# A change to a kernel

A Trainium2 kernel in raw Bass. Each change is traced through the code before it is run; then its result is given, and at the end why.

## The inputs

From the reference program:

~~~python
kernel_name = 'mk_gnn_ffn_d1_gnn_r8_961ee9'
~~~

The reference program's inputs, by name, type and shape:

~~~text
x: float32 [6250, 768]
src: int32 [100000]
dst: int32 [100000]
L0_gnn_W1: float32 [768, 768]
L0_gnn_b1: float32 [768]
L0_gnn_W2: float32 [768, 768]
L0_gnn_b2: float32 [768]
L0_ffn_phi: float32 [768, 32, 32]
L0_ffn_scale: float32 [1]
L0_ffn_w1: float32 [32, 768, 384]
L0_ffn_b1: float32 [32, 384]
L0_ffn_w2: float32 [32, 384, 768]
L0_ffn_b2: float32 [32, 768]
~~~

## The kernel

This version passes the check below. Parts that the changes do not touch are left out, as marked.

~~~python
from contextlib import ExitStack
import concourse.bass as bass
from concourse import mybir
F32 = mybir.dt.float32
F16 = mybir.dt.float16
I32 = mybir.dt.int32
ALU = mybir.AluOpType
ACT = mybir.ActivationFunctionType
AX_X = mybir.AxisListType.X
P = 128
N = 6250
D = 768
E = 100000
DC = D // P
NBR = (N + P - 1) // P
NB = 50
# ... lines 17 to 20 left out
CT = 17
CW = 18
NT = NBR * CT
ACCS = 4
# ... lines 25 to 31 left out
K = NX * NS
H = 384
HC = H // P
KC = K // P
GB = 3
G = P // NS
# ... lines 38 to 45 left out
def wait(eng, sem, value):
    if isinstance(value, int) and value <= 0:
        return
    eng.wait_ge(sem, value)
# ... lines 50 to 65 left out
class Chain:
    def __init__(self, eng, sem):
        self.eng, self.sem, self.n, self.base = eng, sem, 0, 0
    def at(self, base):
        self.base, self.n = base, 0
    def __call__(self, ins):
        self.n += 1
        ins.then_inc(self.sem, 1)
        self.eng.wait_ge(self.sem, self.base + self.n)
def gnn_ffn(nc, x, src, dst, W1, b1, W2, b2, phi, scale, w1, eb1, w2, eb2, out):
    src_pad = nc.dram_tensor("src_pad", (QC * P, P), I32).ap()
# ... lines 77 to 83 stand in the diff
    cw_dram = nc.dram_tensor("cw_dram", (NBR * P, 2 * K), F16).ap()
    with ExitStack() as top:
        def sb(name, shape, dt):
            return top.enter_context(nc.sbuf_tensor(name, shape, dt))
        ident16 = sb("ident16", [P, P], F16)
        valid = sb("valid", [P, NB], F32)
        iota_x = sb("iota_x", [P, P, CW], F16)
        dloc = sb("dloc", [P, NT + CW - CT], F16)
        idx = sb("idx", [P, NT], I32)
        tab = sb("tab", [1, 4 * NBR], I32)
        dinv = sb("dinv", [P, NBR], F32)
        dinv_as = sb("dinv_as", [P, NBR], F32)
        dinv_s2 = sb("dinv_s2", [P, NBR], F32)
# ... lines 97 to 102 stand in the diff
        w1_second = xs[:, DC * K:DC * K + G * DC * H].rearrange("p (g c h) -> p g c h", g=G, c=DC)
        phi_mem, rows_mem = phi_mem.bitcast(F16), rows_mem.bitcast(F16)
        sems = phase_semaphores(nc, top)
        w_in = [nc.alloc_semaphore(f"w_in{q}") for q in range(2)]
        sems.extend(w_in)
        prepare(nc, x, src, dst, src_pad, dst_pad, tab_dram, xs[:, :].rearrange("p (b d) -> p b d", b=NBR), dloc, idx, tab, dinv, dinv_as,
                lnf, lnb, valid, ident16, iota_x, table1, W1, W2, w_in)
        w1_in = [nc.alloc_semaphore(f"w1_in{q}") for q in range(2 * G)]
        w2_in = [nc.alloc_semaphore(f"w2_in{q}") for q in range(G)]
        sems.extend(w1_in + w2_in)
        w1_first = rows_mem[:, 0:2 * G * DC * H].bitcast(F32).rearrange("p (g c h) -> p g c h", g=G, c=DC)
        w2_place = sums_mem[:, :].rearrange("p (g c d) -> p g c d", g=G, c=HC)
        with ExitStack() as mid:
            phi_h = phi_mem[:, 0:DC * K].rearrange("p (c k) -> p c k", c=DC)
            phi_l = phi_mem[:, DC * K:2 * DC * K].rearrange("p (c k) -> p c k", c=DC)
            brow2 = mid.enter_context(nc.sbuf_tensor("brow2", [P, D], F32))
            scl = mid.enter_context(nc.sbuf_tensor("scl", [P, 1], F32))
            with ExitStack() as conv:
                def sbc(name, shape, dt):
                    return conv.enter_context(nc.sbuf_tensor(name, shape, dt))
                Ws = sbc("Ws", [P, 4 * DC * D], F16)
# ... lines 124 to 135 stand in the diff
def prepare(nc, x, src, dst, src_pad, dst_pad, tab_dram, acc, dloc, idx, tab, dinv, dinv_as,
            lnf, lnb, valid, ident16, iota_x, table1, W1, W2, w_in):
    with ExitStack() as ctx:
        sems = phase_semaphores(nc, ctx)
        def sem(name):
            sems.append(nc.alloc_semaphore(name))
            return sems[-1]
        def sb(name, shape, dt):
            return ctx.enter_context(nc.sbuf_tensor(name, shape, dt))
        def ps(name, shape, dt):
            return ctx.enter_context(nc.psum_tensor(name, shape, dt))
# ... lines 147 to 150 left out
        XCH = 7
        NCH = NBR // XCH
# ... lines 153 to 161 left out
        ones32 = sb("ones32", [P, P], F32)
# ... lines 163 to 172 left out
        same, before = (m.rearrange("p (n q) -> p n q", q=QC) for m in pieces(early[:, P * QC + 3 * P:], (NB * QC, NB * QC)))
# ... lines 174 to 261 left out
        x_in = [sem(f"x_in{c}") for c in range(NCH)]
# ... lines 263 to 309 left out
        with nc.Block() as block:
            @block.sync
            def _(sp):
# ... lines 313 to 323 left out
                for b in range(NBR):
                    sp.wait_ge(row_hi, b + 1)
                    sp.wait_ge(row_lo, b + 1)
                    sp.dma_start(table1[b * P:(b + 1) * P, :], stage[:, b % TR, :]).then_inc(stored[b % TR], 16)
                    at = b - (WB + DC - 1)
                    if at >= 0 and at % 2 == 0 and at // 2 < 2 * DC:
                        half, c = divmod(at // 2, DC)
                        sp.dma_start(acc[:, half * WB + c, :], (W1, W2)[half][c * P:(c + 1) * P, :]).then_inc(w_in[half], 16)
# ... lines 332 to 334 left out
                    if b == 28 + 4:
# ... lines 336 to 339 left out
                        sp.dma_start(row[:, :, 2:3], of_bins[:, :, CT - 1, 2:3], allow_slow_non_contiguous=True).then_inc(tab_in, 16)
# ... lines 341 to 344 left out
            def _(pool):
                pool.iota(iota_j[:, :], [[1, P]], base=0, channel_multiplier=0, allow_small_or_imprecise_dtypes=True).then_inc(iotas, 1)
                pool.iota(diff[:, :], [[1, P]], base=0, channel_multiplier=-1, allow_small_or_imprecise_dtypes=True).then_inc(iotas, 1)
                pool.iota(node[:, :], [[P, NB]], base=0, channel_multiplier=1, allow_small_or_imprecise_dtypes=True).then_inc(iotas, 1)
                pool.iota(slot[:, :], [[P, QC]], base=0, channel_multiplier=1, allow_small_or_imprecise_dtypes=True).then_inc(iotas, 1)
                pool.iota(b_num[:, :], [[CT, NBR - 1]], base=CT, channel_multiplier=0, allow_small_or_imprecise_dtypes=True).then_inc(iotas, 1)
                pool.iota(b_id[:, :], [[1, NBR]], base=0, channel_multiplier=0, allow_small_or_imprecise_dtypes=True).then_inc(iotas, 1)
                pool.wait_ge(dst_out, 16)
                pool.wait_ge(bounds_ready, 1)
                pool.indirect_dma_start(out=rows_b[0:NB, :], out_offset=None, in_=dst_pad,
                                        in_offset=bass.IndirectOffsetOnAxis(ap=row_bi[0:NB, 0:1], axis=0)).then_inc(bounds_in, 16)
                pool.wait_ge(rows_ready, 1)
                for b in range(NBR):
                    if b % XCH == 0:
                        wait(pool, counted, b // XCH - 1)
                    pool.indirect_dma_start(out=near[:, b % NEAR, :], out_offset=None, in_=dst_pad,
                                            in_offset=bass.IndirectOffsetOnAxis(ap=row_i[:, b:b + 1], axis=0)).then_inc(near_in[b // XCH % 2], 16)
                pool.wait_ge(steps_ready, 1)
                pool.wait_ge(src_out, 16)
                for q in range(QC):
                    for raw, pad in ((raw_src, src_pad), (raw_dst, dst_pad)):
                        pool.indirect_dma_start(out=raw[:, q, :], out_offset=None, in_=pad,
                                                in_offset=bass.IndirectOffsetOnAxis(ap=tk_i[:, q:q + 1], axis=0)).then_inc(tiles_in, 16)
            @block.scalar
            def _(act):
                def x_sum(c, n):
                    k, b = n_act(c) + n, c * XCH + n
                    if n == 0:
                        act.wait_ge(x_in[c], x_whole(c))
# ... lines 374 to 376 left out
                def x_mean(c):
                    at = c * XCH
                    act.wait_ge(totals, n_act(c + 1))
                    nc.scalar.activation(nmean[:, at:at + BY_ACT[c]], total[:, at:at + BY_ACT[c]], ACT.Copy, scale=-1.0 / D).then_inc(means, 1)
# ... lines 381 to 387 left out
                def roots(c):
                    act.wait_ge(deg_done, c + 1)
                    nc.scalar.activation(dinv[:, chunk(c)], psT[:, 512 + c * XCH:512 + (c + 1) * XCH], ACT.Sqrt).then_inc(rooted, 1)
                    act.wait_ge(var_ready, c + 1)
                    nc.scalar.activation(rstd[:, chunk(c)], rstd[:, chunk(c)], ACT.Sqrt).then_inc(std_ready, 1)
                def high_half(b):
                    act.wait_ge(y_ready, b + 1)
                    wait(act, stored[b % TR], 16 * (b // TR))
                    nc.scalar.activation(stage[:, b % TR, 0:D], ps_y[:, b % YB, 0:D], ACT.Identity, bias=lnb[:, b:b + 1]).then_inc(row_hi, 1)
                act.wait_ge(fills, 3)
                for c in range(0, NBR, XCH):
                    e = min(c + XCH, NBR - 1)
                    act.dma_start(acc[:, c:e, :], x[c * P:e * P, :].rearrange("(b p) d -> p b d", p=P)).then_inc(x_in[c // XCH], 16)
                act.dma_start(acc[0:TAIL, NBR - 1, :], x[(NBR - 1) * P:N, :]).then_inc(x_in[NCH - 1], 16)
# ... lines 402 to 426 left out
            def _(pe):
# ... lines 428 to 460 left out
                def spread():
                    pe.wait_ge(diag_r, 3)
                    nc.tensor.matmul(psT[:, 0:3 * NBR], ones32[:, :], diag_b.rearrange("p q b -> p (q b)"), start=True, stop=True).then_inc(spread_r, 1)
# ... lines 464 to 477 left out
            def _(v):
# ... lines 479 to 504 left out
                v.tensor_tensor(before[:, :, :], iota_x[:, 0:NB, 0:QC], hi16[:, :].unsqueeze(1).to_broadcast([P, NB, QC]), ALU.is_gt).then_inc(codes, 1)
                v.tensor_tensor(same[:, :, :], iota_x[:, 0:NB, 0:QC], hi16[:, :].unsqueeze(1).to_broadcast([P, NB, QC]), ALU.is_equal).then_inc(codes, 1)
                v.tensor_tensor(below[:, :, :], iota_x[:, :, 0:QC], lo16[:, :].unsqueeze(1).to_broadcast([P, P, QC]), ALU.is_gt).then_inc(codes, 1)
# ... lines 508 to 514 left out
                v.tensor_scalar(diag_r16[0:NB, :], ident16[0:NB, 0:NB], row_bf[0:NB, 0:1], None, ALU.mult).then_inc(bounds_diag, 1)
# ... lines 516 to 518 left out
                v.tensor_scalar(diag_c16[0:NB, :], ident16[0:NB, 0:NB], in_row_b[0:NB, 0:1], None, ALU.mult).then_inc(bounds_diag, 1)
# ... lines 520 to 656 left out
                def moments(c, n):
                    b = of_dve(c)[n]
                    v.wait_ge(x_in[c], x_whole(c))
# ... lines 660 to 671 left out
                def scales(c):
# ... lines 673 to 679 left out
                    v.tensor_tensor(lnb[:, chunk(c)], nmean[:, chunk(c)], lnf[:, chunk(c)], ALU.mult).then_inc(factors, 1)
# ... lines 681 to 693 left out
                def tile_codes():
                    v.wait_ge(tiles_t, 1)
                    v.tensor_copy(dloc[:, 0:NT], psT[:, 0:NT]).then_inc(tiles_s, 1)
# ... lines 697 to 733 left out
def as_int(work):
    return work[:, 0:QC, :].rearrange("p q e -> p (q e)").bitcast(I32)
def power_scale(nc, v, link, val, pw, sc, inv, top):
    link(v.tensor_scalar(val, val, 1e-20, None, ALU.max))
    link(v.tensor_scalar(pw.bitcast(I32), val.bitcast(I32), 0x7F800000, None, ALU.bitwise_and))
    link(v.reciprocal(sc, pw))
    link(v.tensor_scalar(sc, sc, top, None, ALU.mult))
    link(v.tensor_scalar(inv, pw, 1.0 / top, None, ALU.mult))
def own_block(eng, tab, i):
    w = eng.value_load(tab[0:1, 4 * i + 1:4 * i + 2], min_val=0, max_val=255)
    return eng.snap(w & 63).with_bounds(min_val=0, max_val=NBR - 1)
def own_sum(eng, tab, i):
    w = eng.value_load(tab[0:1, 4 * i + 1:4 * i + 2], min_val=0, max_val=255)
    return eng.snap(w >> 6).with_bounds(min_val=0, max_val=ACCS - 1)
def donor_sum(eng, tab, i):
    return eng.value_load(tab[0:1, 4 * i + 2:4 * i + 3], min_val=0, max_val=ACCS - 1)
def pieces(mem, sizes):
    at = 0
# ... lines 752 to 758 stand in the diff
        def sem(name):
            sems.append(nc.alloc_semaphore("a_" + name))
            return sems[-1]
        def sb(name, shape, dt):
            return ctx.enter_context(nc.sbuf_tensor("a_" + name, shape, dt))
        acc, own, pick, tmp, v2, h2 = pieces(sums_mem, (ACCS * D, 2 * D, P * CW, D, D, D))
# ... lines 765 to 769 left out
        RING = CT - 1
        ring = rows_mem[:, 0:RING * 2 * D].rearrange("p (t d) -> p t d", t=RING)
        hT = rows_mem[:, RING * 2 * D:].rearrange("p (h d) -> p h d", h=2)
        W1s = tuple(p.rearrange("p (c d) -> p c d", c=DC) for p in pieces(Ws, (DC * D, DC * D)))
        W2s = tuple(p.rearrange("p (c d) -> p c d", c=DC) for p in pieces(Ws[:, 2 * DC * D:], (DC * D, DC * D)))
        Wf1 = phi_f[:, :, :].rearrange("p c k -> p (c k)")[:, 0:DC * D]
        Wf2 = phi_mem[:, 0:2 * DC * D].bitcast(F32)
        sqw = Ws[:, 2 * DC * D:].bitcast(F32)
# ... lines 778 to 780 left out
        NORM_AT = SQ_AT + DC + 2
        RECIP_AT = NORM_AT + 1
        NR = 4
        UNIT_AT = RECIP_AT + NR
# ... lines 785 to 790 stand in the diff
        top = sb("top", [2, 1], F32)
        top_d = sb("top_d", [2, 2], F32)
        bsq = sb("bsq", [P, 1], F32)
        mx = sb("mx", [P, 2], F32)
# ... lines 795 to 805 left out
        base = sb("base", [P, D], F32)
        vT, u, stage = pieces(misc_mem, (D, D, 2 * D))
        vT = vT.bitcast(F16).rearrange("p (h d) -> p h d", h=2)
        stage = stage.bitcast(F16).rearrange("p (s d) -> p s d", s=2)
        part = ctx.enter_context(nc.psum_tensor("a_part", [P, 2 * 1024], F32))
# ... lines 811 to 817 stand in the diff
         ht_hi, ht_lo, prod2, t_hi, t_lo) = (sem(n) for n in (
             "cleared", "picked", "consumed", "based", "owned", "evicted", "zeroed", "wiped", "v_hi", "v_lo", "v_turned", "vt_hi", "vt_lo", "prod1", "biased",
             "h_hi", "h_f", "h_lo", "h_turned", "ht_hi", "ht_lo", "prod2", "t_hi", "t_lo"))
        w1_in, w2_in = w_in
# ... lines 822 to 828 left out
        def acc_rows(a):
            return acc[:, bass.ds(a, 1), :].rearrange("p o d -> p (o d)")
        with nc.Block() as block:
            @block.sync
            def _(sp):
                for i in range(NBR + 4):
                    if i < NBR:
# ... lines 836 to 846 stand in the diff
                        sp.wait_ge(lo1, DC)
                        sp.dma_start(phi_f[:, :, :], phi.rearrange("(c p) e s -> p c (e s)", p=P)).then_inc(p_in, 16)
                        sp.dma_start(scl[:, :], scale.rearrange("(o d) -> o d", o=1).to_broadcast([P, 1])).then_inc(p_in, 16)
                        sp.dma_start(brow2[:, :], b2.rearrange("(o d) -> o d", o=1).to_broadcast([P, D])).then_inc(p_in, 16)
                    j = i - 4
                    if j >= 0:
                        b = own_block(sp, tab, j)
# ... lines 854 to 864 stand in the diff
                    pool.indirect_dma_start(out=ring[:, t, :], out_offset=None, in_=table,
                                            in_offset=bass.IndirectOffsetOnAxis(ap=idx[:, k:k + 1], axis=0)).then_inc(gathered[t], 16)
            @block.scalar
            def _(act):
# ... lines 869 to 871 left out
                def phi_parts(i):
# ... lines 873 to 880 left out
                    if 0 <= c < DC:
                        act.wait_ge(unit, DC)
                        nc.scalar.activation(phi_h[:, c, :], phi_f[:, c, :], ACT.Copy, scale=US).then_inc(hip, 1)
                act.wait_ge(cleared, 1)
                wipe()
                act.wait_ge(w1_in, 16 * DC)
                nc.scalar.activation(sqw, Wf1, ACT.Square, accum_out=f1[:, :]).then_inc(f1_r, 1)
                act.wait_ge(b_in, 16)
                nc.scalar.activation(u[:, :], brow[:, :], ACT.Square, accum_out=bsq[:, :]).then_inc(bsq_r, 1)
                act.wait_ge(w2_in, 16 * DC)
# ... lines 891 to 894 left out
                nc.scalar.activation(flat(W1s[0]), Wf1, ACT.Copy, scale=sc1[:, 0:1]).then_inc(hi1, 1)
                for i in range(NBR + 2):
                    if i < NBR:
# ... lines 898 to 905 left out
                        nc.scalar.activation(v2[:, 0, :], tmp[:, :], ACT.Copy, scale=dinv_as[:, bass.ds(b, 1)]).then_inc(v_hi, 1)
                        if i == 0:
                            act.wait_ge(col_part, 1)
                            nc.scalar.activation(flat(W2s[0]), Wf2, ACT.Copy, scale=sc2[:, 0:1]).then_inc(hi2, 1)
# ... lines 910 to 912 left out
                    if j >= 0:
# ... lines 914 to 917 left out
                        nc.scalar.activation(stage[:, j % 2, 0:D], ps_o[:, 0:D], ACT.Copy, scale=out2[:, 0:1]).then_inc(t_hi, 1)
# ... lines 919 to 929 left out
                    if i < NBR:
# ... lines 931 to 933 left out
                        nc.scalar.activation(h2[:, 0, :], u[:, :], ACT.Relu, scale=dinv_s2[:, bass.ds(b, 1)]).then_inc(h_hi, 1)
            @block.vector
            def _(v):
                def choose(i):
                    v.tensor_tensor(pick[:, i % 2], iota_x[:, :, :],
                                    dloc[:, i * CT:i * CT + CW].unsqueeze(1).to_broadcast([P, P, CW]), ALU.is_equal).then_inc(picked, 1)
                link = Chain(v, dve)
                def weight_maxima():
                    v.wait_ge(w1_in, 16 * DC)
                    v.tensor_reduce(mx[:, 0:1], Wf1, AX_X, ALU.max, apply_absolute_value=True).then_inc(maxed, 1)
                    v.wait_ge(w2_in, 16 * DC)
                    v.tensor_reduce(mx[:, 1:2], Wf2, AX_X, ALU.max, apply_absolute_value=True).then_inc(maxed, 1)
                def weight_scales():
# ... lines 947 to 959 left out
                    link(v.tensor_scalar(dinv_s2[:, :], dinv[:, :], sh[:, 0:1], None, ALU.mult))
# ... lines 961 to 967 left out
                def weight_halves():
# ... lines 969 to 973 left out
                    v.wait_ge(f1_read, 1)
                    link(v.tensor_tensor(top2[:, :], top2[:, :], bsq[:, :], ALU.add))
                    v.wait_ge(col_sum, 1)
# ... lines 977 to 982 stand in the diff
                    link(v.tensor_tensor(out2[:, :], out2[:, :], invh[:, :], ALU.mult))
                    link(v.tensor_tensor(out2[:, :], out2[:, :], st[:, :], ALU.mult))
                    link(v.tensor_scalar(dinv_g[:, :], dinv[:, :], invt[:, 0:1], None, ALU.mult))
                    v.nop().then_inc(out_r, 1)
                def phi_parts(i):
# ... lines 988 to 992 left out
                    if i == NORM_AT:
                        v.wait_ge(rooted, 1)
                        link(v.tensor_scalar(norm, norm, EPS_L2, None, ALU.max))
                        link(v.tensor_scalar(scl[:, :], scl[:, :], 1.0 / (US * US), None, ALU.mult))
# ... lines 997 to 1004 left out
                    if 0 <= c < DC:
                        v.wait_ge(unit, DC)
                        v.wait_ge(hip, c + 1)
                        v.scalar_tensor_tensor(phi_l[:, c, :], phi_f[:, c, :], US, phi_h[:, c, :], ALU.mult, ALU.subtract).then_inc(lop, 1)
                v.memset(zeros[:, :], 0.0).then_inc(cleared, 1)
                choose(0)
                v.memset(ones32[:, :], 1.0).then_inc(ones, 1)
                v.tensor_copy(ident32[:, :], ident16[:, :]).then_inc(ones, 1)
                weight_maxima()
                choose(1)
                def add_own_rows(i):
# ... lines 1016 to 1020 left out
                    v.tensor_tensor(base[:, :], acc_rows(a), own[:, i % 2, 0:D], ALU.add).then_inc(based, 1)
                    v.wait_ge(based, 2 * i + 1)
                    v.tensor_tensor(base[:, :], base[:, :], own[:, i % 2, D:2 * D], ALU.add).then_inc(based, 1)
# ... lines 1024 to 1028 left out
                for i in range(NBR + 2):
                    if i < NBR:
                        b = own_block(v, tab, i)
                        to = donor_sum(v, tab, i)
                        v.wait_ge(consumed, CT * (i + 1))
# ... lines 1034 to 1036 left out
                        v.tensor_tensor(tmp[:, :], part[:, 0:D], base[:, :], ALU.add).then_inc(owned, 1)
# ... lines 1038 to 1040 left out
                        wait(v, v_turned, i)
                        v.scalar_tensor_tensor(v2[:, 1, :], tmp[:, :], dinv_as[:, bass.ds(b, 1)], v2[:, 0, :], ALU.mult, ALU.subtract).then_inc(v_lo, 1)
                        if i == 0:
# ... lines 1044 to 1049 stand in the diff
                        v.wait_ge(t_hi, j + 1)
                        v.scalar_tensor_tensor(stage[:, j % 2, D:2 * D], ps_o[:, 0:D], out2[:, 0:1], stage[:, j % 2, 0:D],
                                               ALU.mult, ALU.subtract).then_inc(t_lo, 1)
# ... lines 1053 to 1064 left out
                    if i < NBR:
                        phi_parts(i)
                        if i == 0:
                            v.wait_ge(hi2, 1)
                            for c in range(DC):
                                v.scalar_tensor_tensor(W2s[1][:, c, :], Wf2[:, c * D:(c + 1) * D], sc2[:, 0:1], W2s[0][:, c, :],
                                                       ALU.mult, ALU.subtract).then_inc(lo2, 1)
                        v.wait_ge(prod1, i + 1)
                        wait(v, h_lo, i)
                        v.scalar_tensor_tensor(u[:, :], ps_o[:, 0:D], inv[:, 0:1], brow[:, :], ALU.mult, ALU.add).then_inc(biased, 1)
                        v.wait_ge(biased, i + 1)
                        v.tensor_scalar(tmp[:, :], u[:, :], dinv_s2[:, bass.ds(b, 1)], 0.0, ALU.mult, ALU.max).then_inc(h_f, 1)
                        v.wait_ge(h_f, i + 1)
# ... lines 1078 to 1080 left out
            def _(pe):
                def product(turned_rows, Ws):
                    for c in range(DC):
                        for half, Wp in ((0, Ws[0]), (0, Ws[1]), (1, Ws[0])):
                            for a, z in ((0, 512), (512, D)):
                                mm = nc.tensor.matmul(ps_o[:, a:z], turned_rows[:, half, c * P:(c + 1) * P], Wp[:, c, a:z],
                                                      start=(c == 0 and half == 0 and Wp is Ws[0]), stop=(c == DC - 1 and half == 1))
# ... lines 1088 to 1093 left out
                for i in range(NBR + 3):
                    def steps(first, last):
                        if i >= NBR:
                            return
                        for t in range(first, last):
# ... lines 1099 to 1101 left out
                            for half in range(2):
                                for a, z in ((0, 512), (512, D)):
                                    mm = nc.tensor.matmul(part[:, bass.ds(to + a, z - a)], pick[:, i % 2, :, t], ring[:, n % RING, half * D + a:half * D + z],
                                                          start=False, stop=(t == CT - 1 and half == 1), skip_group_check=True)
                            mm.then_inc(consumed, 1)
                    if i < NBR:
                        own_tiles = pe.value_load(tab[0:1, 4 * i:4 * i + 1], min_val=0, max_val=CT)
# ... lines 1109 to 1115 left out
                    if i == NORM_AT:
                        pe.wait_ge(sqp_sum, DC - 1)
                        for at in (0, 512):
                            mm = nc.tensor.matmul(ps_s[:, at:at + 512], ones32[:, :], norm[:, at:at + 512], start=True, stop=True)
                        mm.then_inc(normed, 1)
                    if i < NBR:
# ... lines 1122 to 1127 stand in the diff
                        nc.tensor.transpose(ps_o[0:2, 0:P], mx[:, :], ident32[:, :]).then_inc(mx_turned, 1)
                    if i == 1:
                        pe.wait_ge(ones, 2)
                        pe.wait_ge(f1_r, 1)
                        nc.tensor.matmul(ps_s[:, 0:1], ones32[:, :], f1[:, :], start=True, stop=True).then_inc(f1_sum, 1)
                        pe.wait_ge(col_part, 1)
                        for a, z in ((0, 512), (512, D)):
                            mm = nc.tensor.matmul(ps_o[:, a:z], ones32[:, :], u[:, a:z], start=True, stop=True)
# ... lines 1136 to 1144 left out
                    if i == 0:
                        pe.wait_ge(top_r, 1)
                        nc.tensor.matmul(ps_o[:, 512:514], ones32[0:2, :], top_d[:, :], start=True, stop=True).then_inc(allmax, 1)
# ... lines 1148 to 1153 left out
                    if 0 <= i - 1 < NBR:
                        pe.wait_ge(vt_hi, i)
                        pe.wait_ge(vt_lo, i)
                        wait(pe, t_lo, i - 2)
                        if i == 1:
                            pe.wait_ge(lo1, DC)
                            pe.wait_ge(bound_r, 1)
                        product(vT, W1s).then_inc(prod1, 1)
                    steps(10, CT)
XN = 8
DW = 6
ROWS_RING = 14
LATE_BINS = range(NBR - 4, NBR)
def row_places(xn_mem, rows_mem):
    *near, = pieces(xn_mem, (2 * D,) * (XN - 2))
    base, *far = pieces(rows_mem[:, ROWS_RING * 2 * D:], (2 * D,) * 3)
# ... lines 1170 to 1176 stand in the diff
        def sem(name):
            sems.append(nc.alloc_semaphore("m_" + name))
            return sems[-1]
# ... lines 1180 to 1185 stand in the diff
        ng = (NBR + GB - 1) // GB
        acc, own, pick, tmp, xb = pieces(sums_mem, (ACCS * D, 2 * D, P * CW, D, 2 * D))
        acc = acc.rearrange("p (a d) -> p a d", a=ACCS)
        own = own.bitcast(F16).rearrange("p (s d) -> p s d", s=2)
        pick = pick.bitcast(F16).rearrange("p (s n t) -> p s n t", s=2, t=CW)
        xb = xb.rearrange("p (s d) -> p s d", s=2)
        ring = rows_mem[:, 0:RING * 2 * D].rearrange("p (t d) -> p t d", t=RING)
        zeros = sb("zeros", [P, 1], F32)
        base, xn = row_places(xn_mem, rows_mem)
        base = base.bitcast(F32)
        xT = sb("xT", [P, 2, D], F16)
        lg, dwf, cst = pieces(misc_mem, (K, K, K))
# ... lines 1198 to 1216 left out
        x_in = [sem(f"x_in{s}") for s in range(2)]
        x2_out = [sem(f"x2_out{s}") for s in range(2)]
# ... lines 1219 to 1253 left out
        with nc.Block() as block:
            @block.sync
            def _(sp):
                for i in range(NBR + 3):
                    if i < NBR:
                        b = own_block(sp, tab, i)
                        wait(sp, based, 2 * (i - 1))
                        sp.dma_start(own[:, i % 2, :], table[bass.ds(b * P, P), :]).then_inc(self_in[i % 2], 16)
                    j = i - 2
                    if i == NBR + 1:
                        sp.wait_ge(consumed, NT)
                        for q in range(G):
                            sp.dma_start(w1_first[:, q], w1[q].rearrange("(p c) h -> p c h", p=P)).then_inc(w1_in[q], 16)
                    if 0 <= j < NBR:
# ... lines 1268 to 1277 stand in the diff
                        sp.wait_ge(x2_out[1], 16 * (NBR // 2))
                        sp.wait_ge(evicted, 2 * NBR)
                        sp.wait_ge(zeroed, NBR)
                        sp.wait_ge(scaled_u, 3 * NBR)
                        sp.wait_ge(xn_f, NBR)
                        sp.wait_ge(xn_lo, NBR)
                        for q in range(G):
                            sp.dma_start(w2_place[:, q], w2[q].rearrange("(p c) d -> p c d", p=P)).then_inc(w2_in[q], 16)
                    if k == NBR - 1:
                        sp.wait_ge(logits, NBR)
                        for q in range(2):
                            sp.dma_start(w1_second[:, q], w1[G + q].rearrange("(p c) h -> p c h", p=P)).then_inc(w1_in[G + q], 16)
                    if 0 <= k < NBR:
                        b3 = own_block(sp, tab, k)
                        sp.wait_ge(cw_hi, k + 1)
                        sp.wait_ge(cw_lo, k + 1)
                        sp.dma_start(cw_dram[bass.ds(b3 * P, P), :], cst[:, :]).then_inc(cw_out, 16)
                sp.wait_ge(cw_out, 16 * NBR)
                sp.wait_ge(dw_lo, NBR)
                for q in range(2, G):
                    sp.dma_start(w1_second[:, q], w1[G + q].rearrange("(p c) h -> p c h", p=P)).then_inc(w1_in[G + q], 16)
            @block.gpsimd
            def _(pool):
                for n in range(NT):
                    t = n % RING
# ... lines 1303 to 1308 stand in the diff
                    nc.scalar.activation(part[:, :], zeros[:, :].to_broadcast([P, 3 * 512]), ACT.Copy).then_inc(wiped, 1)
                act.wait_ge(cleared, 1)
                wipe()
                nc.scalar.activation(acc[:, :, :], zeros[:, :].unsqueeze(2).to_broadcast([P, ACCS, D]), ACT.Copy).then_inc(cleared, 1)
                for i in range(1, NBR + 2):
                    j, k = i - 1, i - 2
                    if 0 <= j < NBR:
                        a = own_sum(act, tab, j)
# ... lines 1317 to 1322 left out
                    if 0 <= k < NBR:
                        act.wait_ge(logits, k + 1)
                        wait(act, cw_lo, k)
                        nc.scalar.activation(lg[:, :], ps_l[:, :], ACT.Copy, scale=scl[:, 0:1]).then_inc(lg_r, 1)
                    if 0 <= j < NBR:
                        act.wait_ge(coef, j + 1)
                        wait(act, unit_r, xn_free(j))
                        nc.scalar.activation(xn[j % XN][:, 0, :], xb[:, j % 2, :], ACT.Identity, bias=xc[:, 0:1], scale=xf[:, 0:1]).then_inc(xn_hi, 1)
                        nc.scalar.activation(tmp[:, :], xb[:, j % 2, :], ACT.Identity, bias=xc[:, 0:1], scale=xf[:, 0:1]).then_inc(xn_f, 1)
# ... lines 1332 to 1341 left out
                    if 0 <= k < NBR:
# ... lines 1343 to 1347 left out
                        nc.scalar.activation(cst[:, 0:K], lg[:, :], ACT.Copy, scale=rZ[:, 0:1]).then_inc(cw_hi, 1)
            @block.vector
            def _(v):
                link = Chain(v, dve)
                def choose(i):
                    v.tensor_tensor(pick[:, i % 2], iota_x[:, :, :],
                                    dloc[:, i * CT:i * CT + CW].unsqueeze(1).to_broadcast([P, P, CW]), ALU.is_equal).then_inc(picked, 1)
                def add(i, n):
# ... lines 1356 to 1361 left out
                    if g == 0:
                        v.tensor_copy(slots[:, c, a:a + 512], ps_s[:, tile % 2, :]).then_inc(added, 1)
                    else:
                        v.wait_ge(added, tile - (UNITS if g <= whole else DC) + 1)
                        v.tensor_tensor(slots[:, c, a:a + 512], slots[:, c, a:a + 512], ps_s[:, tile % 2, :], ALU.add).then_inc(added, 1)
                v.memset(zeros[:, :], 0.0).then_inc(cleared, 1)
                choose(0)
                def add_own_rows(i):
# ... lines 1370 to 1374 left out
                    v.tensor_tensor(base[:, :], acc_rows(a), own[:, i % 2, 0:D], ALU.add).then_inc(based, 1)
                    v.wait_ge(based, 2 * i + 1)
                    v.tensor_tensor(base[:, :], base[:, :], own[:, i % 2, D:2 * D], ALU.add).then_inc(based, 1)
# ... lines 1378 to 1380 left out
                for i in range(1, last):
                    j, k = i - 1, i - 2
                    if 0 <= j < NBR:
                        b = own_block(v, tab, j)
                        to = donor_sum(v, tab, j)
                        v.wait_ge(consumed, CT * (j + 1))
# ... lines 1387 to 1389 left out
                        for at, f, e in OWN:
                            v.tensor_tensor(tmp[:, f:e], part[:, at:at + e - f], base[:, f:e], ALU.add).then_inc(scaled_u, 1)
# ... lines 1392 to 1395 left out
                        v.scalar_tensor_tensor(tmp[:, :], tmp[:, :], dinv_g[:, bass.ds(b, 1)], brow[:, :], ALU.mult, ALU.add).then_inc(scaled_u, 1)
                        v.wait_ge(scaled_u, 3 * j + 3)
                        v.wait_ge(x_in[j % 2], 16 * (j // 2 + 1))
                        v.tensor_tensor(xb[:, j % 2, :], tmp[:, :], xb[:, j % 2, :], ALU.add).then_inc(x2_r, 1)
                        v.wait_ge(x2_r, j + 1)
                        for q in range(2):
                            v.bn_stats(st[:, q, :], xb[:, j % 2, q * (D // 2):(q + 1) * (D // 2)]).then_inc(stats, 1)
# ... lines 1403 to 1406 left out
                        v.tensor_scalar(sv[:, 1:2], ag[:, 1:2], float(D), None, ALU.mult).then_inc(var_r, 1)
# ... lines 1408 to 1421 left out
                    if 0 <= j < NBR:
                        v.wait_ge(xn_hi, j + 1)
                        v.wait_ge(xn_f, j + 1)
# ... lines 1425 to 1524 left out
def mixture(nc, w1, eb1, w2, eb2, slots, cw_dram, part_dram, x2_dram, ident16, out, rows_mem, w1_first, w1_second, w2s, w1_head, w2_head, iota_x, idx,
            xn_mem, dw_mem, brow2):
    with ExitStack() as ctx:
        sems = phase_semaphores(nc, ctx)
        def sem(name):
            sems.append(nc.alloc_semaphore("e_" + name))
            return sems[-1]
        def sb(name, shape, dt):
            return ctx.enter_context(nc.sbuf_tensor("e_" + name, shape, dt))
# ... lines 1534 to 1539 left out
        RX = 4
# ... lines 1541 to 1566 left out
        xb, pb, ob = rows[0:RX], rows[RX:2 * RX], rows[2 * RX:3 * RX]
# ... lines 1568 to 1581 left out
        inv = sb("inv", [P, 2], F32)
# ... lines 1583 to 1590 left out
        ps_o = ctx.enter_context(nc.psum_tensor("e_po", [P, 2, 1024], F32))
        w1_in = (w1_head, [sem(f"w1_in{q}") for q in range(2 * G)])
        w2_in = (w2_head, [sem(f"w2_in{q}") for q in range(G)])
# ... lines 1594 to 1596 left out
        x_in = [sem(f"x_in{q}") for q in range(RX)]
# ... lines 1598 to 1642 left out
        with nc.Block() as block:
# ... lines 1644 to 1739 left out
            def _(v):
# ... lines 1741 to 1762 left out
                def scale(half):
# ... lines 1764 to 1921 left out
~~~

## The check

Each version is built for the chip and then run in the instruction-level simulator with its race detector on. The run must end, and the outputs must be finite and agree with the reference within bounds. A version can fail by a data race, a semaphore race, a deadlock, NaN or inf, wrong values, a read of memory that it has not written, or a refusal by the build. The simulator fills memory that was never written with NaN and refuses most reads of bytes that still belong to an earlier tile.

## Change 1, to the kernel above

~~~diff
--- before.py
+++ after.py
@@ -77,7 +77,6 @@
     dst_pad = nc.dram_tensor("dst_pad", (QC * P, P), I32).ap()
     tab_dram = nc.dram_tensor("tab_dram", (QC * P, 4), I32).ap()
     table1 = nc.dram_tensor("table1", (NBR * P, 2 * D), F16).ap()
-    x_pad = nc.dram_tensor("x_pad", (NBR * P, D), F32).ap()
     table2 = nc.dram_tensor("table2", (NBR * P, 2 * D), F16).ap()
     x2_dram = nc.dram_tensor("x2_dram", (NBR * P, D), F32).ap()
     part_dram = nc.dram_tensor("part_dram", (NBR * P, D), F32).ap()
@@ -97,6 +96,7 @@
         dinv_g = sb("dinv_g", [P, NBR], F32)
         lnf = sb("lnf", [P, NBR], F32)
         lnb = sb("lnb", [P, NBR], F32)
+        own_rows = lnb[:, :].bitcast(I32)
         xs = sb("xs", [P, NBR * D], F32)
         slots, phi_mem, misc_mem, rows_mem, sums_mem = pieces(xs, (DC * K, DC * K, 4 * D, CT * D, G * HC * D))
         slots = slots.rearrange("p (c k) -> p c k", c=DC)
@@ -124,12 +124,12 @@
                 brow1 = sbc("brow1", [P, D], F32)
                 inv1 = sbc("inv1", [P, 1], F32)
                 out2 = sbc("out2", [P, 1], F32)
-                first_layer(nc, x, x_pad, table1, table2, w_in, b1, b2, phi, scale, Ws, brow1, brow2, inv1, out2, idx, dloc, tab, dinv, dinv_as, dinv_s2,
+                first_layer(nc, table1, table2, own_rows, w_in, b1, b2, phi, scale, Ws, brow1, brow2, inv1, out2, idx, dloc, tab, dinv, dinv_as, dinv_s2,
                             dinv_g, phi_h, phi_l, scl, slots, phi_mem, ident16, iota_x, rows_mem, sums_mem, misc_mem)
             xn_mem = mid.enter_context(nc.sbuf_tensor("xn_mem", [P, (XN - 2) * 2 * D], F16))
             dw_mem = mid.enter_context(nc.sbuf_tensor("dw_mem", [P, DW * 2 * K], F16))
-            second_layer(nc, table2, idx, dloc, tab, dinv_g, brow2, valid, phi_h, phi_l, scl, slots, ident16, iota_x,
-                         x_pad, x2_dram, cw_dram, rows_mem, sums_mem, misc_mem, w1, w2, w1_first, w1_second, w2_place, w1_in, w2_in,
+            second_layer(nc, table2, own_rows, idx, dloc, tab, dinv_g, brow2, valid, phi_h, phi_l, scl, slots, ident16, iota_x,
+                         x, x2_dram, cw_dram, rows_mem, sums_mem, misc_mem, w1, w2, w1_first, w1_second, w2_place, w1_in, w2_in,
                          xn_mem, dw_mem)
             mixture(nc, w1, eb1, w2, eb2, slots, cw_dram, part_dram, x2_dram, ident16, out, rows_mem, w1_first, w1_second, w2_place, w1_in, w2_in,
                     iota_x, idx, xn_mem, dw_mem, brow2)
@@ -752,7 +752,7 @@
     for n in sizes:
         yield mem[:, at:at + n]
         at += n
-def first_layer(nc, x, x_pad, table, table2, w_in, b1, b2, phi, scale, Ws, brow, brow2, inv, out2, idx, dloc, tab, dinv, dinv_as, dinv_s2,
+def first_layer(nc, table, table2, own_rows, w_in, b1, b2, phi, scale, Ws, brow, brow2, inv, out2, idx, dloc, tab, dinv, dinv_as, dinv_s2,
                 dinv_g, phi_h, phi_l, scl, phi_f, phi_mem, ident16, iota_x, rows_mem, sums_mem, misc_mem):
     with ExitStack() as ctx:
         sems = phase_semaphores(nc, ctx)
@@ -785,6 +785,11 @@
         HIGH_AT = UNIT_AT + DC
         assert HIGH_AT + DC + 1 < NBR
         zeros = sb("zeros", [P, 1], F32)
+        part_no = sb("part_no", [P, 1], F32)
+        block_i = sb("block_i", [1, NBR], I32)
+        block_f = sb("block_f", [1, NBR], F32)
+        own_f = sb("own_f", [P, NBR], F32)
+        OWN_AT = 20
         ones32 = sb("ones32", [P, P], F32)
         f1 = sb("f1", [P, 1], F32)
         ident32 = sb("ident32", [P, P], F32)
@@ -811,7 +816,9 @@
         ps_t = ctx.enter_context(nc.psum_tensor("a_ps_t", [P, 2, 1024], F16))
         ps_o = ctx.enter_context(nc.psum_tensor("a_ps_o", [P, 1024], F32))
         gathered = [sem(f"gathered{t}") for t in range(RING)]
-        x_copied = sem("x_copied")
+        in_block = sem("in_block")
+        block_r = sem("block_r")
+        own_of = sem("own_of")
         self_in = [sem(f"self{s}") for s in range(2)]
         stored = [sem(f"stored{s}") for s in range(2)]
         (cleared, picked, consumed, based, owned, evicted, zeroed, wiped, v_hi, v_lo, v_turned, vt_hi, vt_lo, prod1, biased, h_hi, h_f, h_lo, h_turned,
@@ -836,11 +843,6 @@
                         b = own_block(sp, tab, i)
                         wait(sp, based, 2 * (i - 1))
                         sp.dma_start(own[:, i % 2, :], table[bass.ds(b * P, P), :]).then_inc(self_in[i % 2], 16)
-                    if i < NBR - 1:
-                        sp.dma_start(x_pad[i * P:(i + 1) * P, :], x[i * P:(i + 1) * P, :]).then_inc(x_copied, 16)
-                    if i == NBR - 1:
-                        sp.dma_start(x_pad[i * P:N, :], x[i * P:N, :]).then_inc(x_copied, 16)
-                        sp.dma_start(x_pad[N:NBR * P, :], x[0:NBR * P - N, :]).then_inc(x_copied, 16)
                     if i == 0:
                         sp.dma_start(brow[:, :], b1.rearrange("(o d) -> o d", o=1).to_broadcast([P, D])).then_inc(b_in, 16)
                     if i == SQ_AT - 1:
@@ -854,11 +856,11 @@
                         sp.wait_ge(t_hi, j + 1)
                         sp.wait_ge(t_lo, j + 1)
                         sp.dma_start(table2[bass.ds(b * P, P), :], stage[:, j % 2, :]).then_inc(stored[j % 2], 16)
-                sp.wait_ge(x_copied, 16 * (NBR + 1))
                 sp.wait_ge(stored[0], 16 * ((NBR + 1) // 2))
                 sp.wait_ge(stored[1], 16 * (NBR // 2))
             @block.gpsimd
             def _(pool):
+                pool.iota(part_no[:, :], [[1, 1]], base=0, channel_multiplier=1, allow_small_or_imprecise_dtypes=True).then_inc(in_block, 1)
                 for k in range(NT):
                     t = k % RING
                     wait(pool, consumed, k - RING + 1)
@@ -977,6 +979,14 @@
                     link(v.tensor_reduce(col[:, :], ps_o[:, 0:D], AX_X, ALU.max))
                     link(v.scalar_tensor_tensor(top2[:, :], top2[:, :], 2.0, col[:, :], ALU.mult, ALU.mult))
                     v.nop().then_inc(bound_r, 1)
+                def own_blocks():
+                    link(v.tensor_scalar(block_i[:, :], tab[:, :].rearrange("o (b c) -> o b c", c=4)[:, :, 1], 63, None, ALU.bitwise_and))
+                    v.tensor_copy(block_f[:, :], block_i[:, :]).then_inc(block_r, 1)
+                def own_places():
+                    v.wait_ge(in_block, 1)
+                    v.wait_ge(own_of, 1)
+                    link(v.tensor_scalar(own_f[:, :], ps_o[:, 896:896 + NBR], float(P), part_no[:, 0:1], ALU.mult, ALU.add))
+                    v.tensor_scalar(own_rows[:, :], own_f[:, :], float(N - 1), None, ALU.min)
                 def out_scales():
                     v.wait_ge(bound_s, 1)
                     power_scale(nc, v, link, top2[:, :], pw[:, :], st[:, :], invt[:, :], TOP)
@@ -1044,6 +1054,10 @@
                             weight_halves()
                         if i == 1:
                             out_scales()
+                        if i == OWN_AT - 1:
+                            own_blocks()
+                        if i == OWN_AT + 1:
+                            own_places()
                     j = i - 2
                     if j >= 0:
                         v.wait_ge(prod2, j + 1)
@@ -1122,6 +1136,9 @@
                         pe.wait_ge(wiped, 2 * i + 2)
                         pe.wait_ge(picked, i + 1)
                     steps(0, 3)
+                    if i == OWN_AT:
+                        pe.wait_ge(block_r, 1)
+                        nc.tensor.matmul(ps_o[:, 896:896 + NBR], ones32[0:1, :], block_f[:, :], start=True, stop=True).then_inc(own_of, 1)
                     if i == 0:
                         pe.wait_ge(ones, 2)
                         pe.wait_ge(maxed, 2)
@@ -1170,7 +1187,7 @@
     return base, [p.rearrange("p (h d) -> p h d", h=2) for p in near + far]
 def spread(rows, n):
     return rows.rearrange("p (d c) -> p c d", c=n)
-def second_layer(nc, table, idx, dloc, tab, dinv_g, brow, valid, phi_h, phi_l, scl, slots, ident16, iota_x, x_pad, x2_dram, cw_dram,
+def second_layer(nc, table, own_rows, idx, dloc, tab, dinv_g, brow, valid, phi_h, phi_l, scl, slots, ident16, iota_x, x, x2_dram, cw_dram,
                  rows_mem, sums_mem, misc_mem, w1, w2, w1_first, w1_second, w2_place, w1_in, w2_in, xn_mem, dw_mem):
     with ExitStack() as ctx:
         sems = phase_semaphores(nc, ctx)
@@ -1180,6 +1197,7 @@
         def sb(name, shape, dt):
             return ctx.enter_context(nc.sbuf_tensor("m_" + name, shape, dt))
         RING = ROWS_RING
+        X_AT = 12
         UNITS = 2 * DC
         PER = UNITS // GB
         LAG = 5
@@ -1268,10 +1286,6 @@
                         b2 = own_block(sp, tab, j)
                         sp.wait_ge(x2_r, j + 1)
                         sp.dma_start(x2_dram[bass.ds(b2 * P, P), :], xb[:, j % 2, :]).then_inc(x2_out[j % 2], 16)
-                    if i < NBR:
-                        wait(sp, xn_f, i - 1)
-                        wait(sp, x2_out[i % 2], 16 * (i // 2))
-                        sp.dma_start(xb[:, i % 2, :], x_pad[bass.ds(b * P, P), :]).then_inc(x_in[i % 2], 16)
                     k = i - 3
                     if k == NBR - 2:
                         sp.wait_ge(x2_out[0], 16 * ((NBR + 1) // 2))
@@ -1303,6 +1317,12 @@
                     wait(pool, consumed, n - RING + 1)
                     pool.indirect_dma_start(out=ring[:, t, :], out_offset=None, in_=table,
                                             in_offset=bass.IndirectOffsetOnAxis(ap=idx[:, n:n + 1], axis=0)).then_inc(gathered[t], 16)
+                    i, t = divmod(n, CT)
+                    if t == X_AT:
+                        wait(pool, xn_f, i - 1)
+                        wait(pool, x2_out[i % 2], 16 * (i // 2))
+                        pool.indirect_dma_start(out=xb[:, i % 2, :], out_offset=None, in_=x,
+                                                in_offset=bass.IndirectOffsetOnAxis(ap=own_rows[:, i:i + 1], axis=0)).then_inc(x_in[i % 2], 16)
             @block.scalar
             def _(act):
                 def wipe():
~~~

### Trace

1. The diff, in order.
   - `x_pad` is removed. `own_rows` is `lnb` viewed as I32, [128, 49]. Both layer signatures change.
   - First layer, SBUF: `part_no`, `block_i`, `block_f`, `own_f` and `OWN_AT = 20` are added.
   - First layer, semaphores: `x_copied` goes. `in_block`, `block_r` and `own_of` arrive.
   - First layer, sync: the copies of x and their final wait go. gpsimd gains an iota.
   - First layer, vector: `own_blocks` runs at i = 19 and `own_places` at i = 21, both after `v_lo`.
   - First layer, PE: at i = 20 a matmul writes `ps_o[:, 896:945]`.
   - Second layer: the sync load of `xb` becomes an indirect gather on gpsimd at n = 17i + 12, using `own_rows`.

2. Is `lnb` free? It is written by `scales` and read by `high_half`, both inside `prepare`. Neither layer receives it under its old name. `prepare` ends its block before `first_layer` starts, so the bytes are dead by then.

3. Index arithmetic. `tab` viewed as (49, 4) with column 1 gives [1, 49]. `& 63` extracts what `own_block` extracts. The int32 AND keeps raw bits, and the copy makes fp32 values of at most 48. The `link` wait orders the AND before the copy, and `block_r` orders the copy before the matmul. The stationary operand is [1, 128] of ones and the moving one is [1, 49], so every partition receives block number b. `own_places` forms 128b + p, at most 6271, capped at 6249. All values are exact in fp32 and convert exactly to I32. x has rows 0 to 6249, so no index is out of bounds.

4. Operand legality. The matmul output is 49 fp32 columns inside the second bank of `ps_o` (bytes 3584 to 3780 of 4096). The vector read has one PSUM tensor and one [P, 1] SBUF scalar. gpsimd touches SBUF and DRAM only. `part_no` is written before `in_block` rises, and vector waits for it. `ones32` was filled before PE's wait on `ones` at i = 0. `own_f` is waited by `link`. The final write of `own_rows` has no increment, but it sits in the first layer's vector stream, long before that block ends, and its reader is in the next block.

5. Could the gather deadlock? For i = 0 both waits are on values at or below zero and vanish. For i = 2, at n = 46, it waits for `xn_f` 1 and `x2_out[0]` 16. These belong to tile 0, whose gathers end at n = 16. Sync stores tile 0 at its iteration 2, after `based` 2. For i = 48, at n = 828, it needs `xn_f` 47 and `x2_out[0]` 384, that is, tiles up to 46, whose gathers end at n = 798. Vector needs `x_in` of tile j only after `consumed` 17(j+1), and the x gather was issued among that tile's own. No cycle appears in these waits.

6. Do the `xb` bytes stay ordered? Slot i % 2 was last read by the `xn_f` activation and the x2 store of tile i-2. Scalar's `xn_hi` activation precedes `xn_f` on its in-order queue. Both final accesses are waited. The reassignment of `t` by `divmod` comes after `gathered[t]`, and `t` is recomputed next trip. Padding rows now repeat row 6249, still finite; `valid` is still passed to this layer. The removed `x_copied` copies had no other printed consumer.

7. Does the new matmul collide with users of `ps_o`? At PE i = 20, after `steps(0, 3)`, it waits for `block_r`. That increment comes in vector iteration 19, after iteration 18 read product 1 into `u` (`prod1` 19) and after that iteration's `t_lo`, which itself waited for `t_hi`. The write is clear of those reads. A second-product call between the top of PE iteration 20 and this point would matter, but its line is left out. The later products' `start=True` clears bits over the bank, not data, so columns 896 to 944 keep their values.

8. Does the read in `own_places` collide with a product? First, which PE iteration holds the second product? PE runs i up to NBR + 2 = 51. Before product 1 in iteration i stands `wait(pe, t_lo, i - 2)`, so rows up to i-3 must be evicted before `ps_o` is overwritten. Row 19's second product (`prod2` 20) cannot lie in PE iteration 21 before product 1, since that wait asks for `t_lo` 19 only, rows 0 to 18. It cannot follow product 1 there either, because only `steps(10, CT)` follows. It therefore belongs to PE iteration 22.

9. Vector iteration 21 begins with `v.wait_ge(consumed, CT * (i + 1))`, that is 374, satisfied when PE ends iteration 21. PE then enters iteration 22. Vector raises `v_lo` to 22 and enters `own_places`, which waits for `in_block` and `own_of` (set in PE iteration 20), and reads `ps_o[:, 896:945]`. Only afterwards comes `v.wait_ge(prod2, j + 1)` with j = 19.

10. What could hold PE's `prod2` 20 until that read ends? After `v_lo`, the read signals only `dve` through `link`. The first vector step after `own_places` waits for `prod2` 20, so PE cannot wait for any later vector result without deadlock. A wait of PE on `v_lo` would not help, as it rises before the read. No printed PE wait uses `dve`. Product 2 writes `ps_o[:, 512:768]`, the same 2 KiB bank as columns 896 to 944, over all four quadrants.

11. Are disjoint columns enough? The Trainium skill's PSUM page says no: a TensorE write and a VectorE read of one bank and quadrant at once collide even at disjoint columns, and protection must be by bank, not address. The bytes themselves do not overlap, so the values would be right if the two happen not to meet in time.

12. Weighing. Indices, gather order, slot reuse and operand legality close. One fault remains: vector's `own_places` read of the second `ps_o` bank at i = 21 is unordered with PE's second product in iteration 22. Whether it is reported depends on the detector applying the bank rule to unordered accesses or on overlap in the simulated schedule. PE is free to reach that product while vector waits for nothing but old semaphores. The forecast is a PSUM bank conflict, with real room for a pass if only bytes are compared.

Verdict before the run: it fails with a data race (chance of passing: 45 in 100).

### Result

The version failed with a data race.

~~~text
PsumBankConflict: PSUM bank conflict (core 0): PE WRITE(a_ps_o) and the earlier Activation READ(a_ps_o) both use PSUM bank 7, partitions 0-31, and nothing orders them: the earlier instruction is Activation instruction #312 and engine PE is only synchronized with Activation instructions through #311.
Prior Instruction I-8205 : ACT Activation wait:S[a_stored1]>=128 out=[dt.float16@xs_set+29184:[[75264, 128], [1, 768]]] in=[dt.float32@a_ps_o_set:[[1024, 128], [1, 768]], 0, dt.float32@out2_set:[[1, 128], [1, 1]], 0] func=ActivationFunctionType.Copy  update:S[a_t_hi]++1
Current Instruction I-23060 :  PE Matmult wait:S[a_block_r]>=1 out=[dt.float32@a_ps_o_set+896:[[1024, 128], [1, 49]]] in=[dt.float32@a_block_f_set:[[49, 1], [1, 49]], dt.float32@a_ones32_set:[[128, 1], [1, 128]]] start_tensor_calc=True stop_tensor_calc=True tile_size=(32, 128) tile_position=(0, 0)  update:S[a_own_of]++1
~~~

## Trying a fix

The message sets PE's `own_of` matmul against the Activation read with `wait:S[a_stored1]>=128`: 128 = 16 * 8, so row 17's `t_hi` read. `own_blocks` raises `block_r` in vector iteration 19 before that iteration waits for `t_hi` 18, so `block_r` covers row 16 only. The read preceded the matmul, so row 17's second product likely stands in the unprinted top of PE iteration 20. The added wait on `block_r` alone set this off. A repair can free bank 7 before the matmul and hold the next product until `own_places` has read it; the latter is absent too. Just before product 1, after `t_lo` 18, both are possible. Vector reads just before waiting for `prod1` 20. The unsignalled `own_rows` write gets a completion wait too.

~~~diff
--- before.py
+++ after.py
@@ -986,6 +986,7 @@
                     v.wait_ge(in_block, 1)
                     v.wait_ge(own_of, 1)
-                    link(v.tensor_scalar(own_f[:, :], ps_o[:, 896:896 + NBR], float(P), part_no[:, 0:1], ALU.mult, ALU.add))
-                    v.tensor_scalar(own_rows[:, :], own_f[:, :], float(N - 1), None, ALU.min)
+                    v.tensor_scalar(own_f[:, :], ps_o[:, 896:896 + NBR], float(P), part_no[:, 0:1], ALU.mult, ALU.add).then_inc(block_r, 1)
+                    v.wait_ge(block_r, 2)
+                    link(v.tensor_scalar(own_rows[:, :], own_f[:, :], float(N - 1), None, ALU.min))
                 def out_scales():
                     v.wait_ge(bound_s, 1)
@@ -1057,6 +1058,4 @@
                         if i == OWN_AT - 1:
                             own_blocks()
-                        if i == OWN_AT + 1:
-                            own_places()
                     j = i - 2
                     if j >= 0:
@@ -1084,4 +1083,6 @@
                                 v.scalar_tensor_tensor(W2s[1][:, c, :], Wf2[:, c * D:(c + 1) * D], sc2[:, 0:1], W2s[0][:, c, :],
                                                        ALU.mult, ALU.subtract).then_inc(lo2, 1)
+                        if i == OWN_AT - 1:
+                            own_places()
                         v.wait_ge(prod1, i + 1)
                         wait(v, h_lo, i)
@@ -1137,7 +1138,4 @@
                         pe.wait_ge(picked, i + 1)
                     steps(0, 3)
-                    if i == OWN_AT:
-                        pe.wait_ge(block_r, 1)
-                        nc.tensor.matmul(ps_o[:, 896:896 + NBR], ones32[0:1, :], block_f[:, :], start=True, stop=True).then_inc(own_of, 1)
                     if i == 0:
                         pe.wait_ge(ones, 2)
@@ -1173,4 +1171,8 @@
                         pe.wait_ge(vt_lo, i)
                         wait(pe, t_lo, i - 2)
+                        if i == OWN_AT:
+                            pe.wait_ge(block_r, 1)
+                            nc.tensor.matmul(ps_o[:, 896:896 + NBR], ones32[0:1, :], block_f[:, :], start=True, stop=True).then_inc(own_of, 1)
+                            pe.wait_ge(block_r, 2)
                         if i == 1:
                             pe.wait_ge(lo1, DC)
~~~

The matmul now follows `t_lo` 18, which vector raises only after `t_hi` 18, and product 1 waits for `block_r` 2, raised by the read. Vector stops for `own_of` exactly where it would next wait for `prod1` 20, so no new cycle should arise. The second increment of `block_r` comes after PE's first wait, through `own_of`. What remains is a fault in the second layer's gather that this stop hid, or something in left-out lines. Chance of passing: 83 in 100.

The patched version passed the check.

The pass confirms the order around the new matmul; the patched version was not run on a chip. It cures the fault and keeps the whole change. It also makes one product 1 wait for vector's read. No run tested that wait alone. "The added wait on `block_r` alone set this off" is false: the added matmul did, which that wait guarded too weakly. Placing row 17's product was a guess at left-out lines.

## Why change 1 failed

The deciding rule is in the message and the Trainium skill's PSUM page: two engines in one bank and quadrant must be ordered, even at disjoint columns. Before the change, the protection of row 17's evictions was PE's `wait(pe, t_lo, i - 2)` ahead of product 1. The new matmul was placed before it.

The same rule covers vector's read of the new columns, which needs an order with each later product into that bank.

On a chip, the PSUM page gives an error and wrong reads if the two accesses overlap in time; not run.

The trace in hindsight. The forecast of a data race was right, but it rested on another pair of accesses to the same bank. The trace reached a PSUM bank conflict through steps 8 to 11: vector's `own_places` read against row 19's second product. The message names the matmul's write against an Activation read.

Step 7 looked at that write and rightly cleared it of row 16's evictions and of product 1's read. It left row 17 open with "its line is left out", and step 12 did not carry the open point over. Step 8's rule, moved back two rows, puts row 17 in PE iteration 20.

Step 12 is false: "One fault remains" should be two. Its doubt whether the checker uses the bank rule is settled: it does.

The fault of steps 8 to 11 was not reported, and its place in PE iteration 22 is inferred, since the second product's line is left out. The patched version removes it with `pe.wait_ge(block_r, 2)`.

To carry over. When a matmul is added to spare columns of a PSUM bank that other products use, check that the waits on TensorE ahead of it order it after every earlier ScalarE and VectorE access to that bank in the same quadrants, and that each later product into that bank and those quadrants is ordered with the new result's reader, before or after it.
